# A change to a kernel

A Trainium2 kernel in Tile for eight cores. Each change is traced through the code before it is run; then its result is given, and at the end why.

## The inputs

The reference program's inputs, by name, type and shape, before any split over the cores:

~~~text
x: bfloat16 [8, 256, 64, 64]
L0_conv_w_q: bfloat16 [256, 256]
L0_conv_w_kv: bfloat16 [512, 256]
L0_conv_w_sr: bfloat16 [256, 256, 4, 4]
L0_conv_norm_g: bfloat16 [256]
L0_conv_norm_b: bfloat16 [256]
L0_conv_w_out: bfloat16 [256, 256]
L0_conv_gamma_s: bfloat16 [1]
L1_conv_w_qkv: bfloat16 [768, 256]
L1_conv_w_dw: bfloat16 [768, 1, 5, 5]
L1_conv_w_pw: bfloat16 [96, 8, 8]
L1_conv_w_proj: bfloat16 [256, 512]
L1_conv_bn_gamma: bfloat16 [256]
L1_conv_bn_beta: bfloat16 [256]
L1_conv_bn_mean: bfloat16 [256]
L1_conv_bn_var: bfloat16 [256]
~~~

## The kernel

This version passes the check below. Parts that the changes do not touch are left out, as marked.

~~~python
from contextlib import ExitStack
import concourse.bass as bass
from concourse import mybir
from concourse.libnrt import CoreAddress
from concourse.replica_groups import get_dma_mask_from_physical, logical_to_physical_core_id
BF = mybir.dt.bfloat16
F32 = mybir.dt.float32
A = mybir.AluOpType
AF = mybir.ActivationFunctionType
AX = mybir.AxisListType
N_CORES = 8
HEADS = 8
# ... lines 13 to 16 left out
PADW = 68
# ... lines 18 to 20 left out
class Kernel:
    def __init__(self, tc, ins, outs, es):
        self.tc, self.nc, self.ins, self.out, self.es = tc, tc.nc, ins, outs[0], es
        self.const = es.enter_context(tc.sbuf_pool(name="const", bufs=1))
        self.ps = es.enter_context(tc.psum_pool(name="ps", bufs=2))
        self.turn = 0
    def P(self, dt=F32, tag=None):
        n = 512 if dt == F32 else 1024
        if tag is None:
            tag = "MS"[self.turn % 2]
            self.turn += 1
        return self.ps.tile([128, 2, n], dt, tag=tag, name="P" + tag)
    def transpose_weight(self, src, n_ot, n_ct, dst, copy):
        nc = self.nc
        todo = [(ct, ot) for ct in range(n_ct) for ot in range(n_ot)]
        flat = dst.rearrange("p a b -> p (a b)")
        for s in range(0, len(todo), 16):
            part = todo[s : s + 16]
            p = self.P(BF)
            pf = p[:].rearrange("p a b -> p (a b)")
            for n, (ct, ot) in enumerate(part):
                nc.tensor.transpose(
                    pf[:, n * 128 : (n + 1) * 128], src(ot, ct), self.ident[:]
                )
            copy(flat[:, s * 128 : (s + len(part)) * 128], pf[:, : len(part) * 128])
    def attention_safe(self):
        nc, x, qp, att = self.nc, self.x, self.qp, self.att
        kT, vv, wqT, woT, wzT = self.kT, self.vv, self.wqT, self.woT, self.wzT
        ones, oh, mx, ident = self.ones, self.oh, self.mx, self.ident
        V, S, G, T = nc.vector, nc.scalar, nc.gpsimd, nc.tensor
        for ib in range(8):
            sl = slice(512 * ib, 512 * ib + 512)
# ... lines 53 to 59 left out
            for c in range(4):
                m = mx[c % 2]
                for pr in range(2):
                    pm = self.P(tag="S")
# ... lines 64 to 73 left out
                    V.tensor_reduce(
                        m[:].rearrange("p (a r) -> p a r", r=32)[:, 2 * pr : 2 * pr + 2, 0:2],
                        pm[:].rearrange("p a (g j) -> p a g j", g=2),
# ... lines 77 to 79 left out
                T.transpose(pnm[:, 0, 128 * c : 128 * c + 128], m[:], ident[:])
            nm = att.tile([128, 512], BF, name="nm")
            V.tensor_scalar(nm[:], pnm[:, 0, 0:512], -1.0, None, A.mult)
            ao = att.tile([128, 2, 512], BF, name="ao")
            for g in range(2):
                pav = self.P(tag="M")
                for jb in range(2):
                    for pr in range(2):
                        pst = self.P(tag="S")
                        for a2 in range(2):
                            a = 2 * pr + a2
                            r = slice(32 * a, 32 * a + 32)
                            T.matmul(pst[:, a2], lhsT=kT[r, g, 128 * jb : 128 * jb + 128], rhs=q[r, g], start=True, stop=False)
                        for a2 in range(2):
                            a = 2 * pr + a2
                            r = slice(32 * a, 32 * a + 32)
                            T.matmul(pst[:, a2], lhsT=oh[r, g], rhs=nm[r], start=False, stop=True)
                        e = att.tile([128, 2, 512], BF, name="e", bufs=4)
                        S.activation(e[:], pst[:], AF.Exp)
                        for a2 in range(2):
                            a = 2 * pr + a2
                            r = slice(32 * a, 32 * a + 32)
                            h = 4 * g + a
                            T.matmul(pav[r, 0], lhsT=vv[:, jb, 32 * h : 32 * h + 32], rhs=e[:, a2], start=(jb == 0), stop=(jb == 1), skip_group_check=True)
                            T.matmul(pav[r, 1], lhsT=ones[:], rhs=e[:, a2], start=(jb == 0), stop=(jb == 1), skip_group_check=True)
                rc = att.tile([128, 512], F32, name="rc")
                S.activation(rc[:], pav[:, 1], AF.Ln)
                S.activation(rc[:], rc[:], AF.Exp, scale=-1.0)
                V.tensor_tensor(ao[:, g], pav[:, 0], rc[:], A.mult)
            po = self.P(tag="M")
            for m in range(2):
# ... lines 111 to 127 stand in the diff
        nc, x, qp, att = self.nc, self.x, self.qp, self.att
        kT, vv, wqT, woT = self.kT, self.vv, self.wqT, self.woT
        V, S, G, T = nc.vector, nc.scalar, nc.gpsimd, nc.tensor
        const, ones = self.const, self.ones
        qmx = const.tile([128, 8, 2], F32, name="qmx")
        kmx = const.tile([128, 2], F32, name="kmx")
        V.tensor_reduce(kmx[:], kT[:], axis=AX.X, op=A.max, apply_absolute_value=True)
        qs, es, aos, pavs = {}, {}, {}, {}
        def proj_q(ib):
            sl = slice(512 * ib, 512 * ib + 512)
            pq = self.P(tag="M")
            for g in range(2):
                for ct in range(2):
                    T.matmul(pq[:, g], lhsT=wqT[:, ct, g * 128 : (g + 1) * 128], rhs=x[:, ct, sl], start=(ct == 0), stop=(ct == 1))
            q = qs[ib] = att.tile([128, 2, 512], BF, name="q")
            V.tensor_copy(q[:], pq[:])
            V.tensor_reduce(qmx[:, ib], q[:], axis=AX.X, op=A.max, apply_absolute_value=True)
        def sim(n):
            ib, g, jb = n // 4, n // 2 % 2, n % 2
            q = qs[ib]
            pst = [self.P(tag="S"), self.P(tag="S")]
            for a in range(4):
                r = slice(32 * a, 32 * a + 32)
                T.matmul(pst[a // 2][:, a % 2], lhsT=kT[r, g, 128 * jb : 128 * jb + 128], rhs=q[r, g], start=True, stop=True)
            es[n] = []
            for h in range(2):
                e = att.tile([128, 2, 512], BF, name="e", bufs=4)
                S.activation(e[:], pst[h][:], AF.Exp)
                es[n].append(e)
        def av(n):
            ib, g, jb = n // 4, n // 2 % 2, n % 2
            if jb == 0:
                pavs[0] = self.P(tag="M")
            if n % 4 == 0:
                aos[ib] = att.tile([128, 2, 512], BF, name="ao")
            pav = pavs[0]
            for w in range(2):
                for a in range(4):
                    r = slice(32 * a, 32 * a + 32)
                    h = 4 * g + a
                    T.matmul(pav[r, w], lhsT=ones[:] if w else vv[:, jb, 32 * h : 32 * h + 32], rhs=es[n][a // 2][:, a % 2], start=(jb == 0), stop=(jb == 1), skip_group_check=True)
            del es[n]
            if jb == 1:
                rc = att.tile([128, 512], F32, name="rc")
                S.activation(rc[:], pav[:, 1], AF.Ln)
                S.activation(rc[:], rc[:], AF.Exp, scale=-1.0)
                V.tensor_tensor(aos[ib][:, g], pav[:, 0], rc[:], A.mult)
        def out(ib):
            sl = slice(512 * ib, 512 * ib + 512)
            po = self.P(tag="M")
            for m in range(2):
                for g in range(2):
                    T.matmul(po[:, m], lhsT=woT[:, g, m * 128 : (m + 1) * 128], rhs=aos[ib][:, g], start=(g == 0), stop=(g == 1))
            V.tensor_tensor(x[:, :, sl], po[:], x[:, :, sl], A.add)
        def flag():
            qm = const.tile([128, 2], F32, name="qm")
            V.tensor_reduce(qm[:], qmx[:].rearrange("p b g -> p g b"), axis=AX.X, op=A.max)
            V.tensor_tensor(qm[:], qm[:], kmx[:], A.mult)
            pb = self.P(tag="M")
            T.matmul(pb[0:1, 0, 0:128], lhsT=qm[:, 0:1], rhs=self.ident32[:], start=True, stop=True)
            T.matmul(pb[0:1, 1, 0:128], lhsT=qm[:, 1:2], rhs=self.ident32[:], start=True, stop=True)
            hb = const.tile([1, 2, 4], F32, name="hb")
            V.tensor_reduce(hb[:], pb[0:1, :, 0:128].rearrange("p g (a c) -> p g a c", c=32), axis=AX.X, op=A.add)
            ok = const.tile([1, 8], F32, name="ok")
            V.tensor_scalar(ok[:], hb[:].rearrange("p g a -> p (g a)"), LOGIT_CAP, None, A.is_le)
            oks = const.tile([1, 1], F32, name="oks")
            V.tensor_reduce(oks[:], ok[:], axis=AX.X, op=A.min)
            flg = const.tile([1, 1], mybir.dt.int32, name="flg")
            V.tensor_scalar(flg[:], oks[:], -1.0, 1.0, A.mult, A.add)
# ... lines 197 to 203 stand in the diff
                proj_q(ib + 1)
                if ib == 6:
                    flg = flag()
# ... lines 207 to 224 stand in the diff
        for arm in tc.SwitchCoreId([mybir.EngineType.Pool], n=128):
            rank = arm.logical % N_CORES
            dst = logical_to_physical_core_id(arm.logical - rank, arm.node_id_4)
            if rank != 0:
                mask = get_dma_mask_from_physical(int(arm) % 128, dst)
                peer = CoreAddress.from_physical(dst)
                for m in range(2):
                    cc.remote_dma(
                        ya[rank - 1, m], y[:, m], remote_sem=cc.sems[k],
                        pid=peer.pnc, routing_id=peer.rid, dma_engine_mask=mask,
                    )
            elif k == 0:
                cc.wait_entry_barrier(synchronizes=[y_[:] for y_ in self.yas])
    def land(self, cc, k, ya, outv):
        tc, nc = self.tc, self.nc
        for arm in tc.SwitchCoreId([mybir.EngineType.Pool], n=128):
            rank = arm.logical % N_CORES
            if rank == 0:
                base, n = arm.logical, 0
                for r in range(1, N_CORES):
                    src = logical_to_physical_core_id(base + r, arm.node_id_4)
                    n += bin(get_dma_mask_from_physical(src, int(arm) % 128)).count("1")
                cc.wait_inc(cc.sems[k], 2 * n, acquire=[ya[:]])
    def store(self, ya, outv):
        tc, nc = self.tc, self.nc
        for arm in tc.SwitchCoreId([mybir.EngineType.SP], n=128):
            if arm.logical % N_CORES == 0:
                nc.sync.dma_start(out=outv.rearrange("b m p n -> (b m p) n"), in_=ya[:].rearrange("b m p n -> (b m p) n"))
    def build(self):
        tc, nc, ins = self.tc, self.nc, self.ins
        const = self.const
        V, S, G, T = nc.vector, nc.scalar, nc.gpsimd, nc.tensor
        S.preload_act_table_set("natural_log_exp_and_others")
        x = const.tile([128, 2, 4096], BF, name="x")
        xin = ins["x"].rearrange("b (t p) h w -> p t (b h w)", p=128)
        pro_es = ExitStack()
        pro = pro_es.enter_context(tc.sbuf_pool(name="pro", bufs=1))
# ... lines 262 to 272 left out
        wp_n = pro.tile([128, 2, 512], BF, name="wp_n")
        nc.scalar.dma_start(out=wp_n[:], in_=ins["L1_conv_w_proj"].rearrange("(t p) c -> p t c", p=128))
        wz_n = pro.tile([128, 6, 256], BF, name="wz_n")
        dw = pro.tile([128, 6, 25], BF, name="dw")
# ... lines 277 to 280 left out
        for y in range(3):
            for u in range(2):
                t = 2 * y + u
                nc.gpsimd.dma_start(out=wz_n[:, t], in_=wz_in[y, u])
                nc.gpsimd.dma_start(out=dw[:, t], in_=dw_in[y, u])
                nc.gpsimd.dma_start(out=pw[:, t], in_=pw_in[y, u])
        vecs = {}
        small = pro.tile([128, 7, 2], BF, name="small")
        for n, k in enumerate(["L0_conv_norm_g", "L0_conv_norm_b", "L1_conv_bn_gamma", "L1_conv_bn_beta", "L1_conv_bn_mean", "L1_conv_bn_var"]):
            nc.scalar.dma_start(out=small[:, n], in_=ins[k].rearrange("(t p) -> p t", p=128))
        nc.scalar.dma_start(out=small[:, 6, 0:1], in_=ins["L0_conv_gamma_s"].rearrange("(p o) -> p o", o=1).broadcast_to([128, 1]))
        smf = const.tile([128, 7, 2], F32, name="smf")
        V.tensor_copy(smf[:, 0:6], small[:, 0:6])
        V.tensor_copy(smf[:, 6, 0:1], small[:, 6, 0:1])
        ident = const.tile([128, 128], BF, name="ident")
        self.ident = ident
        G.memset(ident[:], 0.0)
        G.affine_select(out=ident[:], in_=ident[:], compare_op=A.not_equal, fill=1.0, base=0, pattern=[[-1, 128]], channel_multiplier=1)
        mask8 = const.tile([128, 16, 8], BF, name="mask8")
        G.memset(mask8[:], 1.0)
        G.affine_select(out=mask8[:], in_=mask8[:], compare_op=A.is_ge, fill=0.0, base=0, pattern=[[-8, 16], [0, 8]], channel_multiplier=1)
        G.affine_select(out=mask8[:], in_=mask8[:], compare_op=A.is_ge, fill=0.0, base=7, pattern=[[8, 16], [0, 8]], channel_multiplier=-1)
        mask8f = mask8[:].rearrange("p a b -> p (a b)")
        ident32 = const.tile([128, 128], F32, name="ident32")
        self.ident32 = ident32
        V.tensor_copy(ident32[:], ident[:])
        ones = const.tile([128, 32], BF, name="ones")
        G.memset(ones[:], 1.0)
        oh = const.tile([128, 2, 128], BF, name="oh")
        G.memset(oh[:], 0.0)
        for a in range(4):
            for g in range(2):
                G.affine_select(out=oh[:, g], in_=oh[:, g], compare_op=A.not_equal, fill=1.0, base=-(32 * a + g), pattern=[[0, 128]], channel_multiplier=1)
        fold = const.tile([128, 4, 32], BF, name="fold")
# ... lines 315 to 332 stand in the diff
        V.tensor_scalar(tmp[:], smf[:, 5], BN_EPS, None, A.add)
        S.activation(tmp[:], tmp[:], AF.Ln)
        S.activation(tmp[:], tmp[:], AF.Exp, scale=-0.5)
        V.tensor_tensor(inv[:], smf[:, 2], tmp[:], A.mult)
        V.tensor_tensor(bnb[:], smf[:, 4], inv[:], A.mult)
        V.tensor_tensor(bnb[:], smf[:, 3], bnb[:], A.subtract)
        for t in range(2):
            V.tensor_scalar(wp_n[:, t], wp_n[:, t], inv[:, t : t + 1], None, A.mult)
            V.tensor_scalar(wo_n[:, t], wo_n[:, t], smf[:, 6, 0:1], None, A.mult)
        vcopy = lambda o, i: V.tensor_copy(o, i)
        scopy = lambda o, i: S.copy(o, i)
        wsrT = pro.tile([128, 32, 256], BF, name="wsrT")
        wsr_v = wsr_n[:].rearrange("p t (k c s) -> p t k s c", k=2, s=16)
        self.transpose_weight(lambda ot, k: wsr_v[:, ot, k // 16, k % 16], 2, 32, wsrT[:], vcopy)
        wqT = const.tile([128, 2, 256], BF, name="wqT")
        self.transpose_weight(lambda ot, ct: wq_n[:, ot, ct * 128 : (ct + 1) * 128], 2, 2, wqT[:], scopy)
        wkvT = const.tile([128, 2, 512], BF, name="wkvT")
        self.transpose_weight(lambda ot, ct: wkv_n[:, ot, ct * 128 : (ct + 1) * 128], 4, 2, wkvT[:], scopy)
        woT = const.tile([128, 2, 256], BF, name="woT")
# ... lines 352 to 360 stand in the diff
            pw[:].unsqueeze(2).broadcast_to([128, 6, 16, 8]),
            mask8[:].unsqueeze(1).broadcast_to([128, 6, 16, 8]),
            A.mult,
        )
        pbd = self.P(BF)
        pbf = pbd[:].rearrange("p a b -> p (a b)")
        for t in range(6):
            T.transpose(pbf[:, t * 128 : (t + 1) * 128], bd[:, t], ident[:])
        bt = pro.tile([128, 6, 32], BF, name="bt")
        for i in range(4):
            V.tensor_copy(
# ... lines 372 to 384 stand in the diff
        for m in range(2):
            for k in range(32):
                ct, tap = k // 16, k % 16
                T.matmul(
                    psr[:, m, 0:256],
                    lhsT=wsrT[:, k, 128 * m : 128 * m + 128],
                    rhs=xs[:, ct, :, tap // 4, :, tap % 4],
                    start=(k == 0),
                    stop=(k == 31),
                )
        xrb = pro.tile([128, 2, 256], BF, name="xrb")
        S.copy(xrb[:], psr[:, :, 0:256])
        avg = pro.tile([128, 128], BF, name="avg")
        V.memset(avg[:], 1.0 / 256.0)
        pst_ = self.P()
        for m in range(2):
            T.matmul(pst_[:, 0, 0:256], lhsT=avg[:], rhs=xrb[:, m], start=(m == 0), stop=(m == 1))
        mu = pro.tile([128, 256], F32, name="mu")
        S.copy(mu[:], pst_[:, 0, 0:256])
        xc = pro.tile([128, 2, 256], F32, name="xc")
        V.tensor_tensor(xc[:], psr[:, :, 0:256], mu[:].unsqueeze(1).broadcast_to([128, 2, 256]), A.subtract)
        sq = pro.tile([128, 2, 256], BF, name="sq")
        V.tensor_tensor(sq[:], xc[:], xc[:], A.mult)
        for m in range(2):
            T.matmul(pst_[:, 1, 0:256], lhsT=avg[:], rhs=sq[:, m], start=(m == 0), stop=(m == 1))
        rs = pro.tile([128, 256], F32, name="rs")
        S.activation(rs[:], pst_[:, 1, 0:256], AF.Ln, bias=eps_t[:, 1:2])
        S.activation(rs[:], rs[:], AF.Exp, scale=-0.5)
        V.tensor_tensor(xc[:], xc[:], rs[:].unsqueeze(1).broadcast_to([128, 2, 256]), A.mult)
        for m in range(2):
            V.tensor_scalar(xrT[:, m], xc[:, m], smf[:, 0, m : m + 1], smf[:, 1, m : m + 1], A.mult, A.add)
        kT = const.tile([128, 2, 256], BF, name="kT")
        vv = const.tile([128, 2, 256], BF, name="vv")
        pk = self.P()
        for g in range(2):
            for ct in range(2):
                T.matmul(pk[:, g, 0:256], lhsT=wkvT[:, ct, g * 128 : (g + 1) * 128], rhs=xrT[:, ct], start=(ct == 0), stop=(ct == 1))
        V.tensor_scalar(kT[:], pk[:, :, 0:256], D ** -0.5, None, A.mult)
        pv = self.P()
        for jb in range(2):
            for ct in range(2):
                T.matmul(pv[:, jb, 0:256], lhsT=xrT[:, ct, jb * 128 : (jb + 1) * 128], rhs=wkvT[:, ct, 256:512], start=(ct == 0), stop=(ct == 1))
        V.tensor_copy(vv[:], pv[:, :, 0:256])
        pro_es.close()
        self.x, self.xin, self.qp = x, xin, qp
        self.kT, self.vv, self.wqT, self.woT, self.wzT = kT, vv, wqT, woT, wzT
        self.ones, self.oh, self.mx = ones, oh, mx
        att_es = ExitStack()
        self.att = att_es.enter_context(tc.sbuf_pool(name="att", bufs=2))
        bad = self.attention_fast()
        with tc.If(bad != 0):
            for t in range(2):
                nc.sync.dma_start(out=x[:, t], in_=xin[:, t])
            self.attention_safe()
# ... lines 439 to 620 stand in the diff
def kernel(tc, ins, outs):
    with ExitStack() as es:
        Kernel(tc, ins, outs, es).build()
~~~

## The check

Each version is built for the chip and then run in the instruction-level simulator with its race detector on. The run must end, and the outputs must be finite and agree with the reference within bounds. A version can fail by a data race, a semaphore race, a deadlock, NaN or inf, wrong values, a read of memory that it has not written, or a refusal by the build. The simulator fills memory that was never written with NaN and refuses most reads of bytes that still belong to an earlier tile. Tile gives a tile its slot at its first write; tiles of one tag take their slots in the order in which the code first writes them, while other ready work may be reordered; a deadlock over slots is found when the kernel is built. The race detector takes semaphore waits and drains, with what follows from them, as order. Queue order serves between TensorE's matmuls and transposes, except in the row-tile case below; on another engine it does not order a compute instruction's write after an earlier compute instruction's read, whatever the distance. It also counts as data races, when nothing orders them, two engines on one PSUM bank and 32-partition quadrant, reads included; two matmuls from different row tiles of one tiling mode into one bank and quadrant; and two Pool instructions in which different Q7 cores both read or both write the same 16 partitions, the cores being counted from each operand's start partition. A wait on an engine's compute instruction covers its earlier compute instructions. Most reads of SBUF or PSUM bytes last written under another tensor's name are refused, padding included.

## Change 1, to the kernel above

~~~diff
--- before.py
+++ after.py
@@ -111,17 +111,28 @@
                 for g in range(2):
                     T.matmul(po[:, m], lhsT=woT[:, g, m * 128 : (m + 1) * 128], rhs=ao[:, g], start=(g == 0), stop=(g == 1))
             V.tensor_tensor(x[:, :, sl], po[:], x[:, :, sl], A.add)
-            for t2 in range(3):
-                self.qkv(ib, t2, S.copy)
-    def qkv(self, ib, t2, copy):
+            if ib % 2 == 1:
+                for s2 in range(6):
+                    self.qkv(ib // 2, s2, S.copy)
+    def qkv(self, c, s2, copy):
         T, x, qp, wzT = self.nc.tensor, self.x, self.qp, self.wzT
-        sl = slice(512 * ib, 512 * ib + 512)
+        xr = x[:].rearrange("p t (h r w) -> p t h r w", r=2, w=64)
         pz = self.P(tag="M")
-        for t in (2 * t2, 2 * t2 + 1):
+        for k in range(2):
+            s = 2 * s2 + k
             for ct in range(2):
-                T.matmul(pz[:, t % 2], lhsT=wzT[:, ct, t * 128 : (t + 1) * 128], rhs=x[:, ct, sl], start=(ct == 0), stop=(ct == 1))
+                for blk in range(2):
+                    for par in range(2):
+                        o = 256 * (s // 4) + 32 * (2 * (s % 4) + blk)
+                        at = 64 * blk + 32 * par
+                        T.matmul(
+                            pz[at : at + 32, k],
+                            lhsT=wzT[:, ct, o : o + 32],
+                            rhs=xr[:, ct, 8 * c : 8 * c + 8, par],
+                            start=(ct == 0), stop=(ct == 1), skip_group_check=True,
+                        )
         copy(
-            qp[:, 2 * t2 : 2 * t2 + 2, 2 + 8 * ib : 10 + 8 * ib, 2:66],
+            qp[:, 2 * s2 : 2 * s2 + 2, 1 + 8 * c : 9 + 8 * c, 2:66],
             pz[:].rearrange("p t (h w) -> p t h w", w=64),
         )
     def attention_fast(self):
@@ -197,7 +208,7 @@
             return flg
         proj_q(0)
         sim(0)
-        flg = None
+        flg, todo = None, []
         for n in range(32):
             ib, s = n // 4, n % 4
             if s == 2 and ib < 7:
@@ -207,18 +218,16 @@
             if n < 31:
                 sim(n + 1)
             av(n)
-            if s == 0 and ib >= 2:
-                self.qkv(ib - 2, 2, V.tensor_copy)
             if s == 1 and ib >= 1:
                 out(ib - 1)
-            if s == 2 and ib >= 1:
-                self.qkv(ib - 1, 0, V.tensor_copy)
-            if s == 3 and ib >= 1:
-                self.qkv(ib - 1, 1, V.tensor_copy)
-        self.qkv(6, 2, V.tensor_copy)
+            elif todo:
+                self.qkv(*todo.pop(0), V.tensor_copy)
+            if s == 1 and ib >= 1 and ib % 2 == 0:
+                todo += [(ib // 2 - 1, s2) for s2 in range(6)]
         out(7)
-        for t2 in range(3):
-            self.qkv(7, t2, S.copy if t2 == 1 else V.tensor_copy)
+        todo += [(3, s2) for s2 in range(6)]
+        for k, t in enumerate(todo):
+            self.qkv(*t, S.copy if k % 2 else V.tensor_copy)
         return nc.values_load(flg[:], min_val=0, max_val=1)
     def send(self, cc, k, y, ya):
         tc = self.tc
@@ -315,18 +324,32 @@
         G.memset(fold[:], 0.0)
         for a in range(-3, 4):
             G.affine_select(out=fold[:], in_=fold[:], compare_op=A.not_equal, fill=1.0, base=32 * a, pattern=[[-32, 4], [-1, 32]], channel_multiplier=1)
+        fold32 = const.tile([128, 2, 2, 32], F32, name="fold32")
+        for par in range(2):
+            V.tensor_copy(fold32[:, :, par], ident[:].rearrange("p (b r c) -> p b r c", b=2, r=2)[:, :, 0])
+        foldx = const.tile([128, 2, 2, 32], F32, name="foldx")
+        for par in range(2):
+            V.tensor_copy(foldx[:, :, par], ident[:].rearrange("p (b r c) -> p b r c", b=2, r=2)[:, :, 1])
+        V.tensor_tensor(fold32[:], fold32[:], foldx[:], A.add)
+        m8 = const.tile([128, 32], BF, name="m8")
+        for i in range(4):
+            V.tensor_copy(m8[32 * i : 32 * i + 32], mask8f[32 * i : 32 * i + 32, 32 * i : 32 * i + 32])
+        ex = const.tile([128, 16, 8], BF, name="ex")
+        G.memset(ex[:], 0.0)
+        for t in range(4):
+            G.affine_select(out=ex[:], in_=ex[:], compare_op=A.not_equal, fill=1.0, base=-32 * t, pattern=[[-1, 16], [0, 8]], channel_multiplier=1)
+        exf = ex[:].rearrange("p a b -> p (a b)")
         eps_t = const.tile([128, 2], F32, name="eps_t")
         V.memset(eps_t[:, 0:1], ATT_EPS)
         V.memset(eps_t[:, 1:2], SR_EPS)
         mx = [const.tile([128, 128], BF, name=f"mx{i}") for i in range(2)]
         for m in mx:
             V.memset(m[:], 0.0)
-        qp = const.tile([128, 6, PADW, PADW], BF, name="qp")
-        for t in range(6):
-            G.memset(qp[:, t, 0:2], 0.0)
-            G.memset(qp[:, t, 66:68], 0.0)
-            G.memset(qp[:, t, 2:66, 0:2], 0.0)
-            G.memset(qp[:, t, 2:66, 66:68], 0.0)
+        qp = const.tile([128, 12, 34, PADW], BF, name="qp")
+        G.memset(qp[:, :, 0], 0.0)
+        G.memset(qp[:, :, 33], 0.0)
+        G.memset(qp[:, :, 1:33, 0:2], 0.0)
+        G.memset(qp[:, :, 1:33, 66:68], 0.0)
         inv = const.tile([128, 2], F32, name="inv")
         bnb = const.tile([128, 2], F32, name="bnb")
         tmp = const.tile([128, 2], F32, name="tmp")
@@ -352,9 +375,16 @@
         self.transpose_weight(lambda ot, ct: wo_n[:, ot, ct * 128 : (ct + 1) * 128], 2, 2, woT[:], scopy)
         wzT = const.tile([128, 2, 768], BF, name="wzT")
         self.transpose_weight(lambda ot, ct: wz_n[:, ot, ct * 128 : (ct + 1) * 128], 6, 2, wzT[:], scopy)
-        wpT = const.tile([128, 4, 256], BF, name="wpT")
-        self.transpose_weight(lambda ot, ct: wp_n[:, ot, ct * 128 : (ct + 1) * 128], 2, 4, wpT[:], scopy)
-        wc = const.tile([128, 6, 25, 32], BF, name="wc")
+        wp2 = pro.tile([128, 2, 4, 2, 2, 32], BF, name="wp2")
+        for t in range(2):
+            for par in range(2):
+                V.tensor_copy(wp2[:, t, :, :, par], wp_n[:, t, 0:256].rearrange("p (a b c) -> p a b c", a=4, b=2))
+        wp2f = wp2[:].rearrange("p t a b d c -> p t (a b d c)")
+        wpR = const.tile([128, 4, 256], BF, name="wpR")
+        self.transpose_weight(lambda ot, ct: wp2f[:, ot, ct * 128 : (ct + 1) * 128], 2, 4, wpR[:], scopy)
+        wpA = const.tile([128, 2, 256], BF, name="wpA")
+        self.transpose_weight(lambda ot, ct: wp_n[:, ot, 256 + ct * 128 : 256 + (ct + 1) * 128], 2, 2, wpA[:], scopy)
+        wc = const.tile([128, 12, 3, 5, 64], BF, name="wc")
         bd = pro.tile([128, 6, 128], BF, name="bd")
         V.tensor_tensor(
             bd[:].rearrange("p t (g i) -> p t g i", i=8),
@@ -372,13 +402,35 @@
                 bt[32 * i : 32 * i + 32],
                 pbf[32 * i : 32 * i + 32, : 6 * 128].rearrange("p (t k) -> p t k", t=6)[:, :, 32 * i : 32 * i + 32],
             )
-        for t in range(6):
-            G.tensor_tensor(
-                wc[:, t],
-                bt[:, t].unsqueeze(1).broadcast_to([128, 25, 32]),
-                dw[:, t].unsqueeze(2).broadcast_to([128, 25, 32]),
-                A.mult,
-            )
+        perm = pro.tile([128, 2, 2, 2, 2, 32], BF, name="perm")
+        V.memset(perm[:], 0.0)
+        for hi in range(2):
+            V.tensor_copy(perm[:, :, hi, :, hi], ident[:].rearrange("p (q b c) -> p q b c", q=2, b=2))
+        dwp = pro.tile([128, 6, 35], BF, name="dwp")
+        V.memset(dwp[:], 0.0)
+        V.tensor_copy(dwp[:, :, 5:30], dw[:])
+        b2 = pro.tile([128, 6, 2, 32], BF, name="b2")
+        dw6 = pro.tile([128, 6, 2, 30], BF, name="dw6")
+        pw2 = self.P()
+        pd2 = self.P()
+        for q in range(2):
+            for hi in range(2):
+                pm_ = perm[:, q, hi].rearrange("p a b c -> p (a b c)")
+                T.matmul(pw2[:, q, 0:192], lhsT=pm_, rhs=bt[:].rearrange("p t c -> p (t c)"), start=(hi == 0), stop=(hi == 1))
+                T.matmul(pd2[:, q, 0:180], lhsT=pm_, rhs=dwp[:, :, 5 * hi : 5 * hi + 30], start=(hi == 0), stop=(hi == 1))
+        for q in range(2):
+            V.tensor_copy(b2[:, :, q], pw2[:, q, 0:192].rearrange("p (t c) -> p t c", t=6))
+            V.tensor_copy(dw6[:, :, q], pd2[:, q, 0:180].rearrange("p (t c) -> p t c", t=6))
+        b2f = b2[:].rearrange("p t q c -> p (t q) c")
+        d6f = dw6[:].rearrange("p t q (k c) -> p (t q) k c", c=5)
+        for dp in range(3):
+            for ho in range(2):
+                G.tensor_tensor(
+                    wc[:, :, dp, :, 32 * ho : 32 * ho + 32],
+                    b2f.unsqueeze(2).broadcast_to([128, 12, 5, 32]),
+                    d6f[:, :, 2 * dp + 1 - ho].unsqueeze(3).broadcast_to([128, 12, 5, 32]),
+                    A.mult,
+                )
         xs = x[:].rearrange("p t (h a w b) -> p t h a w b", h=16, a=4, b=4)
         xrT = pro.tile([128, 2, 256], BF, name="xrT")
         psr = self.P()
@@ -439,182 +491,252 @@
         att_es.close()
         l1 = self.es.enter_context(tc.sbuf_pool(name="l1", bufs=1))
         rot = self.es.enter_context(tc.sbuf_pool(name="rot", bufs=2))
-        kvr = l1.tile([128, 2, 132], F32, name="kvr")
+        rq = l1.tile([128, 4, 4, 512], BF, name="rq")
+        aq = l1.tile([128, 8, 2, 512], BF, name="aq")
+        mask16 = mask8[:, :, 0]
+        kvm = l1.tile([128, 4, 2, 2, 32], BF, name="kvm")
+        V.memset(kvm[:], 0.0)
+        ksr = l1.tile([128, 4], F32, name="ksr")
+        pkv, kvts = {}, {}
+        chunks = [(pr, k) for pr in range(4) for k in range(17)]
+        qf = qp[:].rearrange("p t h w -> p t (h w)")
+        def raw_t(n):
+            part = chunks[8 * n : 8 * n + 8]
+            pt = self.P(BF, tag="M")
+            for y in range(2):
+                for i, (pr, k) in enumerate(part):
+                    at = PADW + 128 * k
+                    T.transpose(pt[:, y, 128 * i : 128 * i + 128], qf[:, 4 + 4 * y + pr, at : at + 128], ident[:])
+            kvt = kvts[n] = rot.tile([128, 2, 1024], BF, name="kvt")
+            w = 128 * len(part)
+            V.tensor_scalar(kvt[:, 0, :w], pt[:, 0, :w], 0.0, None, A.max)
+            S.copy(kvt[:, 1, :w], pt[:, 1, :w])
+        def raw_mm(n):
+            kvt = kvts.pop(n)
+            for i, (pr, k) in enumerate(chunks[8 * n : 8 * n + 8]):
+                if k == 0:
+                    pkv[pr] = self.P(tag="S")
+                p = pkv[pr]
+                cs = slice(128 * i, 128 * i + 128)
+                st, sp = k == 0, k == 16
+                T.matmul(p[:, 0, 0:128], lhsT=kvt[:, 1, cs], rhs=kvt[:, 0, cs], start=st, stop=sp)
+                T.matmul(p[:, 1, 0:1], lhsT=kvt[:, 0, cs], rhs=ones[:, 0:1], start=st, stop=sp)
+                if not sp:
+                    continue
+                for blk in range(2):
+                    for par in range(2):
+                        at = 64 * blk + 32 * par
+                        r_ = slice(at, at + 32)
+                        V.tensor_tensor(
+                            kvm[r_, pr, blk],
+                            p[r_, 0, at : at + 32].unsqueeze(1).broadcast_to([32, 2, 32]),
+                            m8[r_].unsqueeze(1).broadcast_to([32, 2, 32]),
+                            A.mult,
+                        )
+                V.tensor_copy(ksr[:, pr : pr + 1], p[:, 1, 0:1])
+        raw_t(0)
+        for n in range(9):
+            if n < 8:
+                raw_t(n + 1)
+            raw_mm(n)
+        for pr in range(4):
+            V.tensor_scalar(
+                rq[:, pr].rearrange("p c (h w) -> p (c h) w", w=64), qp[:, pr, 1:33, 2:66], 0.0, None, A.max
+            )
+        dnr = l1.tile([128, 4, 2, 16], BF, name="dnr")
+        wmr = l1.tile([128, 4, 256], BF, name="wmr")
+        foldf = fold32[:].rearrange("p a b c -> p (a b c)")
+        def raw_weights():
+            pks = self.P(tag="M")
+            T.matmul(pks[:, 0, 0:4], lhsT=foldf, rhs=ksr[:], start=True, stop=True)
+            ks = l1.tile([128, 4], F32, name="ksr2")
+            V.tensor_copy(ks[:], pks[:, 0, 0:4])
+            for pr in range(4):
+                V.tensor_scalar(dnr[:, pr], mask16.unsqueeze(1).broadcast_to([128, 2, 16]), ks[:, pr : pr + 1], None, A.mult)
+            pm = self.P(tag="M")
+            pmf = pm[:].rearrange("p a (b n) -> p (a b) n", n=256)
+            for pr in range(4):
+                T.matmul(pmf[:, pr], lhsT=kvm[:, pr].rearrange("p a b c -> p (a b c)"), rhs=wpR[:, pr], start=True, stop=True)
+            V.tensor_copy(wmr[:], pmf)
+        def den(q, dn):
+            pd = self.P(tag="M")
+            for n in range(8):
+                t = slice(32 * (n % 4), 32 * (n % 4) + 32)
+                T.matmul(pd[t, n // 4], lhsT=dn(n).rearrange("p a b -> p (a b)"), rhs=q(n), start=True, stop=True, skip_group_check=True)
+            l = rot.tile([128, 2, 512], F32, name="l")
+            S.activation(l[:], pd[:], AF.Ln, bias=eps_t[:, 0:1])
+            rd = rot.tile([128, 2, 512], BF, name="rd")
+            S.activation(rd[:], l[:], AF.Exp, scale=-1.0)
+            return rd
+        def scale_q(q, rd, h):
+            pe = [self.P(tag="M"), self.P(tag="M")]
+            for k in range(4):
+                t = slice(32 * k, 32 * k + 32)
+                T.matmul(pe[k // 2][:, k % 2], lhsT=exf[t], rhs=rd[t, h], start=True, stop=True)
+            for k in range(4):
+                V.tensor_tensor(q(4 * h + k), pe[k // 2][:, k % 2], q(4 * h + k), A.mult)
+        def raw_den(r):
+            q = lambda n: rq[:, n % 4, 2 * r + n // 4]
+            return q, den(q, lambda n: dnr[:, n % 4])
+        ksp = l1.tile([128, 8, 2], F32, name="ksp")
         kva = l1.tile([128, 2, 32], F32, name="kva")
-        V.memset(kvr[:], 0.0)
-        V.memset(kva[:], 0.0)
-        rq = l1.tile([128, 2, 4096], BF, name="rq")
-        for u in range(2):
-            for r in range(4):
-                G.tensor_scalar(
-                    rq[:, u, 1024 * r : 1024 * r + 1024].rearrange("p (h w) -> p h w", w=64),
-                    qp[:, u, 2 + 16 * r : 18 + 16 * r, 2:66], 0.0, None, A.max,
+        def conv(s, r):
+            p = self.P(tag="S")
+            for dp in range(3):
+                for dx in range(5):
+                    for a in range(2):
+                        for c in range(2):
+                            rp = 16 * r + 8 * c + dp
+                            k_ = slice(64 * a, 64 * a + 64)
+                            T.matmul(
+                                p[64 * c : 64 * c + 64, a],
+                                lhsT=wc[k_, s, dp, dx],
+                                rhs=qp[k_, s, rp : rp + 8, dx : dx + 64],
+                                start=(dp == 0 and dx == 0),
+                                stop=(dp == 2 and dx == 4),
+                                skip_group_check=True,
+                            )
+            return p
+        kts, vts = {}, {}
+        def conv_k(pr, r):
+            p = conv(4 + pr, r)
+            kc = rot.tile([128, 2, 512], BF, name="kc")
+            for a in range(2):
+                S.activation(kc[:, a], p[:, a], AF.Relu, accum_out=ksp[:, 2 * pr + a, r : r + 1])
+            kt = kts[pr, r] = rot.tile([128, 16, 2, 32], BF, name=f"kt{r}")
+            for a in range(2):
+                V.transpose(kt[:, :, a], kc[:, a].rearrange("p (b c) -> p b c", c=32))
+        def conv_v(pr, r):
+            p = conv(8 + pr, r)
+            vc = rot.tile([128, 2, 512], BF, name="vc")
+            S.copy(vc[:], p[:])
+            vt = vts[pr, r] = rot.tile([128, 16, 2, 32], BF, name=f"vt{r}")
+            for a in range(2):
+                V.transpose(vt[:, :, a], vc[:, a].rearrange("p (b c) -> p b c", c=32))
+        def conv_q(pr, r):
+            p = conv(pr, r)
+            S.activation(aq[:, 2 * pr : 2 * pr + 2, r], p[:], AF.Relu)
+        def agg_kv(pr):
+            pka = self.P(tag="M")
+            o = 64 * (pr % 2)
+            for r in range(2):
+                kt, vt = kts.pop((pr, r)), vts.pop((pr, r))
+                for pb in range(16):
+                    T.matmul(
+                        pka[o : o + 64, 0, 0:64],
+                        lhsT=vt[:, pb].rearrange("p a c -> p (a c)"),
+                        rhs=kt[:, pb].rearrange("p a c -> p (a c)"),
+                        start=(r == 0 and pb == 0), stop=(r == 1 and pb == 15),
+                    )
+            for a in range(2):
+                at = o + 32 * a
+                V.tensor_copy(kva[at : at + 32, pr // 2], pka[at : at + 32, 0, 32 * a : 32 * a + 32])
+        kam = l1.tile([128, 2, 4, 32], BF, name="kam")
+        wma = l1.tile([128, 8, 256], BF, name="wma")
+        dna = l1.tile([128, 8, 2, 16], BF, name="dna")
+        fold4 = l1.tile([128, 128], F32, name="fold4")
+        V.tensor_copy(fold4[:], fold[:].rearrange("p a b -> p (a b)"))
+        def agg_weights():
+            for u in range(2):
+                V.tensor_tensor(
+                    kam[:, u],
+                    kva[:, u].unsqueeze(1).broadcast_to([128, 4, 32]),
+                    m8[:].unsqueeze(1).broadcast_to([128, 4, 32]),
+                    A.mult,
                 )
-        qf = qp[:].rearrange("p t h w -> p t (h w)")
-        for u in range(2):
-            for c0 in range(0, 34, 8):
-                n = min(8, 34 - c0)
-                kvt = rot.tile([128, 2, 1024], BF, name="kvt")
-                pt = self.P(BF)
-                for y in range(2):
-                    for c in range(n):
-                        at = 2 * PADW + 128 * (c0 + c)
-                        T.transpose(pt[:, y, 128 * c : 128 * c + 128], qf[:, 2 + 2 * y + u, at : at + 128], ident[:])
-                V.tensor_scalar(kvt[:, 0, : 128 * n], pt[:, 0, : 128 * n], 0.0, None, A.max)
-                V.tensor_copy(kvt[:, 1, : 128 * n], pt[:, 1, : 128 * n])
-                pkv = self.P()
-                for c in range(n):
-                    cs = slice(128 * c, 128 * c + 128)
-                    T.matmul(pkv[:, 0, 0:128], lhsT=kvt[:, 1, cs], rhs=kvt[:, 0, cs], start=(c == 0), stop=(c == n - 1))
-                    T.matmul(pkv[:, 1, 0:1], lhsT=kvt[:, 0, cs], rhs=ones[:, 0:1], start=(c == 0), stop=(c == n - 1))
-                V.tensor_tensor(kvr[:, u, 0:128], pkv[:, 0, 0:128], kvr[:, u, 0:128], A.add)
-                V.tensor_tensor(kvr[:, u, 128:129], pkv[:, 1, 0:1], kvr[:, u, 128:129], A.add)
-        aq = l1.tile([128, 2, 4, 2, 512], BF, name="aq")
-        ksp = l1.tile([128, 2, 4, 2], F32, name="ksp")
-        def conv(t, r, sink):
-            pcs = [self.P(), self.P()]
-            for tap in range(25):
-                dy, dx = tap // 5, tap % 5
-                for i in range(4):
-                    for j in range(4):
-                        row = 32 * r + 8 * j + dy
-                        T.matmul(
-                            pcs[i // 2][32 * j : 32 * j + 32, i % 2],
-                            lhsT=wc[32 * i : 32 * i + 32, t, tap],
-                            rhs=qp[32 * i : 32 * i + 32, t, row : row + 8, dx : dx + 64],
-                            start=(tap == 0),
-                            stop=(tap == 24),
-                            skip_group_check=True,
-                        )
-            sink(pcs)
-        for u in range(2):
-            for r in range(2):
-                kt = rot.tile([128, 4, 512], BF, name="kt")
-                vt = rot.tile([128, 4, 512], BF, name="vt")
-                def ksink(pcs):
-                    kc = rot.tile([128, 4, 512], BF, name="kc")
-                    for i in range(4):
-                        S.activation(kc[:, i], pcs[i // 2][:, i % 2], AF.Relu, accum_out=ksp[:, u, i, r : r + 1])
-                    for i in range(4):
-                        V.transpose(kt[:, i], kc[:, i])
-                def vsink(pcs):
-                    vc = rot.tile([128, 4, 512], BF, name="vc")
-                    for h in range(2):
-                        S.copy(vc[:, 2 * h : 2 * h + 2], pcs[h][:])
-                    for i in range(4):
-                        V.transpose(vt[:, i], vc[:, i])
-                conv(2 + u, r, ksink)
-                conv(4 + u, r, vsink)
-                pka = self.P()
-                for i in range(4):
-                    for pb in range(16):
-                        T.matmul(
-                            pka[32 * i : 32 * i + 32, 0, 0:32],
-                            lhsT=vt[:, i, 32 * pb : 32 * pb + 32],
-                            rhs=kt[:, i, 32 * pb : 32 * pb + 32],
-                            start=(pb == 0),
-                            stop=(pb == 15),
-                            skip_group_check=True,
-                        )
-                V.tensor_tensor(kva[:, u], pka[:, 0, 0:32], kva[:, u], A.add)
-        for u in range(2):
-            for r in range(2):
-                def qsink(pcs):
-                    for h in range(2):
-                        S.activation(aq[:, u, 2 * h : 2 * h + 2, r], pcs[h][:], AF.Relu)
-                conv(u, r, qsink)
-        kvm = l1.tile([128, 2, 128], BF, name="kvm")
-        dnr = l1.tile([128, 2, 128], BF, name="dnr")
-        for u in range(2):
-            V.tensor_tensor(kvm[:, u], kvr[:, u, 0:128], mask8f, A.mult)
-            V.tensor_scalar(dnr[:, u], mask8f, kvr[:, u, 128:129], None, A.mult)
-        wmr = l1.tile([128, 2, 256], BF, name="wmr")
-        pw_ = self.P()
-        for u in range(2):
-            T.matmul(pw_[:, u, 0:256], lhsT=kvm[:, u], rhs=wpT[:, u], start=True, stop=True)
-        V.tensor_copy(wmr[:], pw_[:, :, 0:256])
-        kam = l1.tile([128, 2, 4, 32], BF, name="kam")
-        m8 = l1.tile([128, 32], BF, name="m8")
-        for i in range(4):
-            V.tensor_copy(m8[32 * i : 32 * i + 32], mask8f[32 * i : 32 * i + 32, 32 * i : 32 * i + 32])
-        for u in range(2):
-            V.tensor_tensor(
-                kam[:, u],
-                kva[:, u].unsqueeze(1).broadcast_to([128, 4, 32]),
-                m8[:].unsqueeze(1).broadcast_to([128, 4, 32]),
-                A.mult,
-            )
-        wma = l1.tile([128, 2, 4, 256], BF, name="wma")
-        for i2 in range(2):
-            for u in range(2):
-                pa = self.P()
-                for ii in range(2):
-                    i = 2 * i2 + ii
-                    r_ = slice(32 * i, 32 * i + 32)
-                    T.matmul(pa[:, ii, 0:256], lhsT=kam[r_, u].rearrange("p j d -> p (j d)"), rhs=wpT[r_, 2 + u], start=True, stop=True)
-                V.tensor_copy(wma[:, u, 2 * i2 : 2 * i2 + 2], pa[:, :, 0:256])
-        ksb = l1.tile([128, 8], F32, name="ksb")
-        ksh = l1.tile([128, 8], BF, name="ksh")
-        ksl = l1.tile([128, 8], BF, name="ksl")
-        V.tensor_tensor(ksb[:], ksp[:].rearrange("p u i r -> p (u i) r")[:, :, 0], ksp[:].rearrange("p u i r -> p (u i) r")[:, :, 1], A.add)
-        V.tensor_copy(ksh[:], ksb[:])
-        V.tensor_tensor(ksl[:], ksb[:], ksh[:], A.subtract)
-        pks = self.P()
-        foldf = fold[:].rearrange("p a b -> p (a b)")
-        T.matmul(pks[:, 0, 0:8], lhsT=foldf, rhs=ksh[:], start=True, stop=False)
-        T.matmul(pks[:, 0, 0:8], lhsT=foldf, rhs=ksl[:], start=False, stop=True)
-        ks = l1.tile([128, 8], F32, name="ks")
-        V.tensor_copy(ks[:], pks[:, 0, 0:8])
-        dna = l1.tile([128, 8, 128], BF, name="dna")
-        for b in range(8):
-            V.tensor_scalar(dna[:, b], mask8f, ks[:, b : b + 1], None, A.mult)
+            for i2 in range(2):
+                for u in range(2):
+                    pa = self.P(tag="M")
+                    for ii in range(2):
+                        i = 2 * i2 + ii
+                        r_ = slice(32 * i, 32 * i + 32)
+                        T.matmul(pa[:, ii, 0:256], lhsT=kam[r_, u].rearrange("p j d -> p (j d)"), rhs=wpA[r_, u], start=True, stop=True)
+                    V.tensor_copy(wma[:, 4 * u + 2 * i2 : 4 * u + 2 * i2 + 2], pa[:, :, 0:256])
+            ksb = l1.tile([128, 8], F32, name="ksb")
+            V.tensor_tensor(ksb[:], ksp[:, :, 0], ksp[:, :, 1], A.add)
+            pks = self.P(tag="M")
+            T.matmul(pks[:, 0, 0:8], lhsT=fold4[:], rhs=ksb[:], start=True, stop=True)
+            ks = l1.tile([128, 8], F32, name="ks")
+            V.tensor_copy(ks[:], pks[:, 0, 0:8])
+            for b in range(8):
+                V.tensor_scalar(dna[:, b], mask16.unsqueeze(1).broadcast_to([128, 2, 16]), ks[:, b : b + 1], None, A.mult)
+        xr = x[:].rearrange("p t (h r w) -> p t h r w", r=2, w=64)
+        pys = {}
+        def proj_raw(r, m, tag):
+            py = pys[r, m] = [self.P(tag=tag), self.P(tag=tag)]
+            ms = slice(128 * m, 128 * m + 128)
+            def raw(flip, start):
+                for pr in range(4):
+                    for c in range(2):
+                        for ho in range(2):
+                            at = 64 * (c ^ flip) + 32 * ho
+                            T.matmul(py[c][:, ho], lhsT=wmr[at : at + 32, pr, ms], rhs=rq[at : at + 32, pr, 2 * r + c], start=(start and pr == 0), stop=False)
+            raw(1, True)
+            for c in range(2):
+                for ho in range(2):
+                    T.matmul(py[c][:, ho], lhsT=ident[:], rhs=xr[:, m, 16 * r + 8 * c : 16 * r + 8 * c + 8, ho], start=False, stop=False)
+            raw(0, False)
+        def proj_agg(r, m):
+            py = pys.pop((r, m))
+            ms = slice(128 * m, 128 * m + 128)
+            for b in range(8):
+                for j in range(4):
+                    js = slice(32 * j, 32 * j + 32)
+                    T.matmul(py[j // 2][:, j % 2], lhsT=wma[js, b, ms], rhs=aq[js, b, r], start=False, stop=(b == 7))
+            for c in range(2):
+                o = xr[:, m, 16 * r + 8 * c : 16 * r + 8 * c + 8].rearrange("p h r w -> p r h w")
+                i = py[c][:].rearrange("p r (h w) -> p r h w", w=64)
+                if c:
+                    S.activation(o, i, AF.Identity, bias=bnb[:, m : m + 1])
+                else:
+                    V.tensor_scalar(o, i, bnb[:, m : m + 1], None, A.add)
+            nc.sync.dma_start(out=outv[0, m, :, 2048 * r : 2048 * r + 2048], in_=x[:, m, 2048 * r : 2048 * r + 2048])
         ya = [nc.dram_tensor(f"y_all{r}", [7, 2, 128, 2048], BF) for r in range(2)]
         outv = self.out.rearrange("b (m p) h w -> b m p (h w)", p=128)
-        aqf = aq[:].rearrange("p u i r n -> p (u i) r n")
-        def recip(pd):
-            l = rot.tile([128, 2, 512], F32, name="l")
-            S.activation(l[:], pd[:], AF.Ln, bias=eps_t[:, 0:1])
-            rr = rot.tile([128, 2, 512], BF, name="rr")
-            S.activation(rr[:], l[:], AF.Exp, scale=-1.0)
-            return rr
-        ys = [x[:, :, 2048 * r : 2048 * r + 2048] for r in range(2)]
         self.yas = ya
         with tc.collective(replica_groups=[list(range(N_CORES))], shared_outs=[y_[:] for y_ in ya], sems=2) as cc:
-            for r in range(2):
-                qa = rot.tile([128, 8, 512], BF, name="qa", bufs=1)
-                for b2 in range(4):
-                    pd = self.P()
-                    for k in range(2):
-                        b = 2 * b2 + k
-                        T.matmul(pd[:, k], lhsT=dna[:, b], rhs=aqf[:, b, r], start=True, stop=True)
-                    rr = recip(pd)
-                    V.tensor_tensor(qa[:, 2 * b2 : 2 * b2 + 2], aqf[:, 2 * b2 : 2 * b2 + 2, r], rr[:], A.mult)
-                qr = rot.tile([128, 2, 4, 512], BF, name="qr", bufs=1)
-                for u in range(2):
-                    for j2 in range(2):
-                        pd = self.P()
-                        for k in range(2):
-                            n = 2048 * r + 512 * (2 * j2 + k)
-                            T.matmul(pd[:, k], lhsT=dnr[:, u], rhs=rq[:, u, n : n + 512], start=True, stop=True)
-                        rr = recip(pd)
-                        n = 2048 * r + 1024 * j2
-                        V.tensor_tensor(qr[:, u, 2 * j2 : 2 * j2 + 2], rq[:, u, n : n + 1024].rearrange("p (k n) -> p k n", k=2), rr[:], A.mult)
-                for m in range(2):
-                    py = [self.P(), self.P()]
-                    ms = slice(128 * m, 128 * m + 128)
-                    for u in range(2):
-                        for j in range(4):
-                            T.matmul(py[j // 2][:, j % 2], lhsT=wmr[:, u, ms], rhs=qr[:, u, j], start=(u == 0), stop=False)
-                    for b in range(8):
-                        for j in range(4):
-                            js = slice(32 * j, 32 * j + 32)
-                            T.matmul(py[j // 2][:, j % 2], lhsT=wma[js, b // 4, b % 4, ms], rhs=qa[js, b], start=False, stop=(b == 7))
-                    for h in range(2):
-                        n = 2048 * r + 1024 * h
-                        y = x[:, m, n : n + 1024]
-                        V.scalar_tensor_tensor(y, py[h][:].rearrange("p a b -> p (a b)"), bnb[:, m : m + 1], x[:, m, n : n + 1024], A.add, A.add)
-                    nc.sync.dma_start(out=outv[0, m, :, 2048 * r : 2048 * r + 2048], in_=ys[r][:, m])
-                self.send(cc, r, ys[r], ya[r])
+            raw_weights()
+            pend = None
+            for pr in range(4):
+                conv_k(pr, 0)
+                if pend is not None:
+                    agg_kv(pend)
+                conv_k(pr, 1)
+                if pr < 2:
+                    q_, rd_ = raw_den(pr)
+                conv_v(pr, 0)
+                if pr < 2:
+                    scale_q(q_, rd_, 0)
+                    scale_q(q_, rd_, 1)
+                conv_v(pr, 1)
+                pend = pr
+            conv_q(0, 0)
+            agg_kv(3)
+            conv_q(1, 0)
+            agg_weights()
+            conv_q(2, 0)
+            conv_q(3, 0)
+            aqr = [lambda n, r=r: aq[:, n, r] for r in range(2)]
+            conv_q(0, 1)
+            rd = den(aqr[0], lambda n: dna[:, n])
+            conv_q(1, 1)
+            scale_q(aqr[0], rd, 0)
+            scale_q(aqr[0], rd, 1)
+            conv_q(2, 1)
+            proj_raw(0, 0, "M")
+            proj_agg(0, 0)
+            conv_q(3, 1)
+            proj_raw(0, 1, "M")
+            proj_agg(0, 1)
+            self.send(cc, 0, x[:, :, 0:2048], ya[0])
+            proj_raw(1, 0, "S")
+            rd = den(aqr[1], lambda n: dna[:, n])
+            scale_q(aqr[1], rd, 0)
+            scale_q(aqr[1], rd, 1)
+            proj_agg(1, 0)
+            proj_raw(1, 1, "M")
+            proj_agg(1, 1)
+            self.send(cc, 1, x[:, :, 2048:4096], ya[1])
             for r in range(2):
                 self.land(cc, r, ya[r], None)
                 self.store(ya[r], outv[1:8, :, :, 2048 * r : 2048 * r + 2048])
~~~

### Trace

1. The diff in order.
- `attention_safe`: `qkv` runs after each odd `ib`, six times. `qkv` writes `pz` (tag M) in 32-partition column tiles and copies into `qp`.
- `attention_fast`: a `todo` list feeds `qkv`.
- Constants: `fold32`, `foldx`, `m8`, `ex`; `qp` becomes [128,12,34,68].
- Weights: `wp2`, `wpR`, `wpA`, and `wc` as [128,12,3,5,64].
- `perm`, `dwp`, `b2`, `dw6`, through PSUM `pw2`, `pd2`.
- Layer 1: `raw_t`/`raw_mm`, `den`/`scale_q`, `conv*`, `agg*`, `proj_*`, with tags M and S explicit and most of the work inside `tc.collective`.

2. `todo`. Does `qkv` ever read x before `out`? Items for c = ib//2-1 are appended at s=1 of ib=2,4,6, after `out(ib-1)`. c=0 needs ib 0 and 1, both done. Pops come at s=0,2,3: ib=2 takes two, ib=3 three, ib=4 s=0 the sixth. After ib=7 one item of c=2 remains; `out(7)` and c=3 follow. All 24 calls run, in a sound order. At most `pav` and one other M tile are held, so two slots suffice.

3. `qkv`. `pz[at : at + 32, k]` is K=128, M=32, in four distinct quadrants. With `ct` outermost, each quadrant gets start at ct=0 and stop at ct=1. The Trainium skill's PSUM page says first_mm clears only the bank in the quadrants written, so the quadrants stay independent. The destination `1 + 8 * c : 9 + 8 * c` covers rows 1..8 up to 25..32; memsets cover rows 0 and 33 and columns 0:2 and 66:68. No byte of `qp` is left unwritten.

4. Convolution weights. `perm[:, :, hi, :, hi]` is [128,2,2,32], matching ident viewed as q,b,c. `pw2` places `bt` at both parities; `pd2` gives parity par the taps `dwp[5*par+j]`. dwp row i is dy=i-1, so `dw6` row k is dy=par+k-1. `wc` uses k=2dp+1-ho, giving dy=2dp+par-ho. For output row 2R+ho and input row 2(R+dp-1)+par, the needed tap is 2dp+par-ho: equal. k spans 0..5 and the dwp row at most 6, inside 35 elements. (t,q) flattens to 4y+2u+q, the same s that `qkv` uses.

5. `conv` indices. The last is r=1, c=1, dp=2: rp=26, rows 26:34 of 34. `k_` gives two 64-row tiles, but a selects the bank (`p[64 * c : 64 * c + 64, a]`), so different row tiles never share a bank. Start and stop hold per quadrant group.

6. `raw_t`/`raw_mm`. There are 68 chunks; n runs 0..8, the last with 4. The last read ends at 68+128*17=2244, under 2312, and covers exactly rows 1..32. V reads `pt[:, 0]` and S `pt[:, 1]`: 1024 bf16 is 2 KiB, so these are different banks. The interleaved groups in `p[:, 0]` and `p[:, 1]` also have separate banks. Two `kvt` buffers hold n and n+1. `kvm` zeros the cross blocks first, then fills (blk,par) rows; the product with `wpR` sums over parity, as `wp2` repeats the columns per parity. Shapes [32,2,32] agree.

7. `den`/`scale_q`. Are rows 16..31 of each `rd` quadrant undefined, with zero weight times NaN? `dnr` and `dna` are [2,16] with both halves equal, so those rows repeat the finite denominators. `ex` is one at p=32t+g only for g<16. n=4h+k agrees between `pd[t, n // 4]` and `rd[t, h]`. The four `exf[t]` row tiles go to four banks. The in-place V product takes one PSUM input and one SBUF input, which is legal.

8. Transposes and aggregate. `kt0` and `kt1` have two buffers each: at `conv_k(pr,0)` the pr-1 tile is still held and pr-2 was consumed by `agg_kv`. `V.transpose` works on 32x32 blocks SBUF to SBUF, bf16 in and out, and places pixels on partitions. `pka[o : o + 64]` diagonal blocks fill every quadrant of `kva` for u=0,1, so the dropped memset is not missed. Block index 4u+2*i2+ii equals 2pr+a in `aq`. `ksp` is written for all 8 blocks and both r before `agg_weights`.

9. `proj_raw`, bank (c,ho). Do two row tiles write one bank unordered? `raw(1, True)` uses rows 64*(1-c)+32*ho; `raw(0, False)` uses 64*c+32*ho. Between them stands `T.matmul(py[c][:, ho], lhsT=ident[:]`, with K=128. It occupies every row group, so it cannot run beside a 32-row matmul; the Trainium skill's tensor page has MATMULs start and end in program order, and concurrency only between tiles of the array. In each bank the first set precedes the full-array matmul and the second follows it. `proj_agg` uses js=32j with j=2c+ho, the same row tile as `raw(0)`. The wider risk is whether the detector takes the full-array matmul as order; nothing printed denies it.

10. Slots in the tail. `proj_raw(0,0,"M")` takes both M slots and `proj_agg(0,0)` follows directly. `proj_raw(1,0,"S")` takes both S slots after the last `conv`; `den` and `scale_q` use M, released by V and S reads. `proj_raw(1,1,"M")` comes after. No cycle forms.

11. Output. V and S split py[0] and py[1], four different banks; `xr` writes are disjoint. The ident matmul has read x before the PSUM values they wait for. S and V writes finish ahead of the DMA and `send` through Tile's tracking. `bnb[:, m : m + 1]` is fp32 [128,1]. Identity is a filler function in every table set.

12. Space. `wc` grows by 13,440 B and other constants by about 2.4 KB; `rot` falls from 69,632 to 45,056 B (8192+8192+4096+4096+8192+4096+8192). l1 stays near 42 KB. The layer-1 peak falls. `pro` grows about 5 KB, but closes before att, l1 and rot open.

13. Weighing. Indices, group flags, slots and written bytes all close. The riskiest access is the pair of row tiles on each `py` bank, closed by the full-array identity matmuls between them. A pass is the forecast, with a PSUM race the main alternative.

Verdict before the run: it passes the check (chance of passing: 77 in 100).

### Result

The version failed with a data race.

~~~text
concourse.bass_interp.WorkerRaceCondition: Worker process crashed during simulation: 1 (exit code 1), 2 (exit code 1), 3 (exit code 1), 4 (exit code 1), 5 (exit code 1), 6 (exit code 1), 7 (exit code 1), 8 (exit code 1)
Worker 1 raised bass_rust.PsumBankConflict: PSUM bank conflict (core 0): PE WRITE(PM_5701) and the earlier PE WRITE(PM_5701) both use PSUM bank 0, partitions 0-31, and nothing orders them: the earlier instruction is PE instruction #5762 and engine PE is only synchronized with PE instructions through #5646. PSUM collision: two Tensor Engine matmuls from different row tiles (stationary operands at SBUF partitions 64 and 0, tiling mode 32x128) write the same PSUM bank quadrant (partitions 0-127 and 0-127) without ordering. The PE array runs different row tiles of one tiling mode concurrently; on  [cut]
Prior Instruction I-5715 :  PE Matmult out=[dt.float32@PM_5701_set:[[1024, 128], [1, 512]]] in=[dt.bfloat16@rq_3565_set+530432:[[8192, 32], [1, 512]], dt.bfloat16@wmr_3907_set+66304:[[1024, 32], [1, 128]]] start_tensor_calc=False stop_tensor_calc=False tile_size=(32, 128) tile_position=(64, 0) ldweights=False  layer=timed_kernel
Current Instruction I-5723 :  PE Matmult out=[dt.float32@PM_5701_set:[[1024, 128], [1, 512]]] in=[dt.bfloat16@rq_3565_set:[[8192, 32], [1, 512]], dt.bfloat16@wmr_3907_set:[[1024, 32], [1, 128]]] start_tensor_calc=False stop_tensor_calc=False tile_size=(32, 128) tile_position=(0, 0) ldweights=False  layer=timed_kernel
Prior Instruction Traceback:
File "kernel.py", line 745, in kernel
Kernel(tc, ins, outs, es).build()
File "kernel.py", line 726, in build
proj_raw(0, 0, "M")
File "kernel.py", line 674, in proj_raw
raw(1, True)
File "kernel.py", line 673, in raw
~~~

## Trying a fix

Step 9 found this pair: PM_5701 is `py`, I-5715 comes from `raw(1, True)` at row tile 64 and I-5723 from `raw(0, False)` at row tile 0. The K=128 identity matmul between them did not count as order for the detector. Folding both 32-row products into K=128 removes the pair.

~~~diff
--- before.py
+++ after.py
@@ -545,5 +545,6 @@
             )
         dnr = l1.tile([128, 4, 2, 16], BF, name="dnr")
-        wmr = l1.tile([128, 4, 256], BF, name="wmr")
+        wmr = l1.tile([128, 4, 2, 256], BF, name="wmr")
+        V.memset(wmr[:], 0.0)
         foldf = fold32[:].rearrange("p a b c -> p (a b c)")
         def raw_weights():
@@ -558,5 +559,8 @@
             for pr in range(4):
                 T.matmul(pmf[:, pr], lhsT=kvm[:, pr].rearrange("p a b c -> p (a b c)"), rhs=wpR[:, pr], start=True, stop=True)
-            V.tensor_copy(wmr[:], pmf)
+            for blk in range(2):
+                for par in range(2):
+                    at = 64 * blk + 32 * par
+                    V.tensor_copy(wmr[at : at + 32, :, par], pmf[at : at + 32])
         def den(q, dn):
             pd = self.P(tag="M")
@@ -666,15 +670,11 @@
             py = pys[r, m] = [self.P(tag=tag), self.P(tag=tag)]
             ms = slice(128 * m, 128 * m + 128)
-            def raw(flip, start):
-                for pr in range(4):
-                    for c in range(2):
-                        for ho in range(2):
-                            at = 64 * (c ^ flip) + 32 * ho
-                            T.matmul(py[c][:, ho], lhsT=wmr[at : at + 32, pr, ms], rhs=rq[at : at + 32, pr, 2 * r + c], start=(start and pr == 0), stop=False)
-            raw(1, True)
+            for pr in range(4):
+                for c in range(2):
+                    for ho in range(2):
+                        T.matmul(py[c][:, ho], lhsT=wmr[:, pr, ho, ms], rhs=rq[:, pr, 2 * r + c], start=(pr == 0), stop=False)
             for c in range(2):
                 for ho in range(2):
                     T.matmul(py[c][:, ho], lhsT=ident[:], rhs=xr[:, m, 16 * r + 8 * c : 16 * r + 8 * c + 8, ho], start=False, stop=False)
-            raw(0, False)
         def proj_agg(r, m):
             py = pys.pop((r, m))
~~~

Each `py` bank now takes full-array matmuls and then only the row tile 32*j of `proj_agg`, the mix of modes that the passing kernel already had. `wmr[:, pr, ho]` is zero where the parity differs from `ho`, and `rq` is finite, so the sums stay the same. `wmr` grows by 2,048 bytes, to roughly 200,000 of about 212,800 in all. The remaining risk is a second fault in the tail: the output writes, the sends or the values. Chance of passing: 86 in 100.

The patched version passed the check.

The pass confirms that the pair of row tiles was the fault and that the zero-padded `wmr` keeps the values within bounds; the patched version was not run on a chip. The patch cures the fault. It gives up the 32-row tiling of the raw product: 16 full-array matmuls replace 32 smaller ones in each `proj_raw`, half of their weight rows are zero, and `wmr` doubles. The space total in the forecast is an estimate.

## Why change 1 failed

The deciding rule is printed with the check: queue order serves between TensorE's matmuls and transposes, "except in the row-tile case below", which is two matmuls from different row tiles of one tiling mode into one bank and quadrant. The Trainium skill's PSUM page adds that different row tiles cannot access one bank at the same time, and that software must synchronize them.

Before the change, each `py` bank took full-array matmuls with `wmr[:, u, ms]` and then only the one row tile `js`.

Chip harm is unclear: that page measures error 1004 for such row tiles writing together, but no run shows whether full-array matmuls standing between them prevent the overlap.

The trace in hindsight. Step 9 met the right pair and closed it wrongly. It relied on the order in which MATMULs start and end, which is order on the queue, and the check excludes that for different row tiles of one tiling mode into one bank and quadrant. The step even noted that the detector might not take the full-array matmul as order, then closed with "nothing printed denies it"; the printed exception does. Listing every row tile that writes bank (0,0), which gives 64 and then 0, and looking for a semaphore wait or a drain between them would have shown it.

Step 6's "exactly rows 1..32" holds: 17 chunks of 128 are 2176 elements, which is 32 rows of 68 with the padding columns included, and those were memset to zero. Step 8's point about the dropped memset and step 10's slots hold as well, and the patched version leaves both as they were.

To carry over. When matmuls from different row tiles of one tiling mode write one PSUM bank and quadrant, look for a semaphore wait or a drain that orders them; a full-array matmul in between did not satisfy this detector.
